# A change to a kernel

A Trainium2 kernel in raw Bass. Each change is traced through the code before it is run; then its result is given, and at the end why.

## The inputs

From the reference program:

~~~python
kernel_name = 'mk_conv_seq_d2_conv_nhwc768_r4_295d19'
~~~

The reference program's inputs, by name, type and shape:

~~~text
x: float32 [1, 48, 48, 192]
L0_conv_qkv_w: float32 [192, 576]
L0_conv_qkv_b: float32 [576]
L0_conv_proj_w: float32 [192, 192]
L0_conv_proj_b: float32 [192]
L0_conv_rel_pos_h: float32 [95, 16]
L0_conv_rel_pos_w: float32 [95, 16]
L0_conv_ln1_g: float32 [192]
L0_conv_ln1_b: float32 [192]
L0_conv_ln2_g: float32 [192]
L0_conv_ln2_b: float32 [192]
L0_conv_mlp_w1: float32 [192, 768]
L0_conv_mlp_b1: float32 [768]
L0_conv_mlp_w2: float32 [768, 192]
L0_conv_mlp_b2: float32 [192]
L1_conv_g1: float32 [192]
L1_conv_be1: float32 [192]
L1_conv_g2: float32 [192]
L1_conv_be2: float32 [192]
L1_conv_w1: float32 [8, 24, 24, 2]
L1_conv_b1: float32 [8, 24, 2]
L1_conv_w2: float32 [8, 24, 24, 2]
L1_conv_b2: float32 [8, 24, 2]
L1_conv_fc1_w: float32 [192, 768]
L1_conv_fc1_b: float32 [768]
L1_conv_fc2_w: float32 [768, 192]
L1_conv_fc2_b: float32 [192]
~~~

## The kernel

This version passes the check below. Parts that the changes do not touch are left out, as marked.

~~~python
from contextlib import ExitStack
import concourse.bass as bass
from concourse import mybir
F32 = mybir.dt.float32
F16 = mybir.dt.float16
ALU = mybir.AluOpType
ACT = mybir.ActivationFunctionType
AX = mybir.AxisListType.X
ds = bass.ds
S = 48
N = S * S
C = 192
C2 = C // 2
NH = 12
HD = C // NH
# ... lines 16 to 19 left out
NC = NT // CT
# ... lines 21 to 23 left out
KT = N // 128
QW = 2 * CW
NQ = N // QW
STEPS = NQ * KT
GS = STEPS // NQ
MP = 5
MW = 464
GT = KT // NQ
GU = GT * MP
LEAD = 15
# ... lines 34 to 56 left out
def wait_used(eng, sem, count):
    if not (isinstance(count, int) and count <= 0):
        eng.wait_ge(sem, count)
# ... lines 60 to 70 left out
    nc.vector.tensor_scalar(rstd[:, 0, :], mv[:, :, 1], EPS, None, ALU.add).then_inc(sem["var"], 1)
def norm_chunk(dve, nc, src, stats, mv, rstd, dst, sem, n, dst_free, beside_root=lambda: None):
    norm_stats(dve, nc, src, stats, mv, rstd, sem, n)
    beside_root()
    dve.wait_ge(sem["rstd"], n + 1)
    dst_free()
    for t in range(CT):
        ins = nc.vector.tensor_scalar(dst[:, t, :], src[:, t, :], mv[:, t, 0:1], rstd[:, 1, t:t + 1],
                                      ALU.subtract, ALU.mult)
    ins.then_inc(sem["out"], 1)
def norm_root(pool, nc, rstd, sem, n):
    pool.wait_ge(sem["var"], n + 1)
    nc.gpsimd.tensor_tensor(rstd[:, 1, :], rstd[:, 0, :], rstd[:, 2, :], ALU.pow).then_inc(sem["rstd"], 1)
def build(nc, d, out):
    ctx = ExitStack()
    with ctx:
        def sb(name, shape, dt=F32, where=ctx):
            return where.enter_context(nc.sbuf_tensor(name, shape, dt))
        def sem(name):
            return ctx.enter_context(nc.semaphore(name))
        def norm_sems(name):
            return {k: sem(f"{name}_{k}") for k in ("stats", "mean", "var", "rstd", "out")}
        kq_d = nc.dram_tensor("kq_d", (2, 2, C, N), F16).ap()
        qw_d = nc.dram_tensor("qw_d", (2, C, N), F16).ap()
        rel_d = nc.dram_tensor("rel_d", (2, NH, S, 2, N), F16).ap()
        m_d = nc.dram_tensor("m_d", (2, QW), F16).ap()
        u1_d = nc.dram_tensor("u1_d", (S, 2, KF, C), F32).ap()
        x3_d = nc.dram_tensor("x3_d", (N, C), F32).ap()
# ... lines 99 to 104 stand in the diff
        attn = sb("attn", [T, NT, C])
        v_all = sb("v_all", [128, NH, KT, HD])
        w_qkv = sb("w_qkv", [C2 + 1, 2, 3 * C])
        w_proj = sb("w_proj", [C2 + 1, 2, C])
        w_up = [sb("w_up0", [C2, 2, 2, HID], F16)]
        w_dn = [sb("w_dn0", [128, 2, HM, C], F16)]
        b_up = [sb(f"b_up{i}", [128, HM]) for i in range(2)]
        gain = [sb(f"gain{i}", [C2, 2]) for i in range(3)]
        shift = [sb(f"shift{i}", [C2, 2]) for i in range(3)]
        rows = sb("rows", [128, 4, C])
        ident = sb("ident", [128, 128])
        mask = sb("mask", [2 * S, 3])
        sel = sb("sel", [128, 2, HD + 1])
        dft_w = sb("dft_w", [T, 4 * KF])
        idft_w = sb("idft_w", [4 * KF, T])
        dft_h = sb("dft_h", [2 * S, 2, 2 * S])
        dft_hi = sb("dft_hi", [FP, 2 * S])
        f_w = sb("f_w", [FP, 2, FG, 2, FR])
        f_b1 = sb("f_b1", [FP, FG])
        f_b2s = sb("f_b2s", [FP, C])
        table_in = sb("table_in", [T, CT])
        with ExitStack() as r:
            qc0, kc0 = (sb(n, [128, N], F16, r) for n in ("qc0", "kc0"))
        xin = sb("xin", [T, CT, C])
        xh2 = [sb(f"xh{i}", [T, CT, C]) for i in range(2)]
        stats = sb("stats", [T, CT, 6])
        mv = sb("mv", [T, CT, 2])
        rstd = sb("rstd", [T, 3, CT])
        khlw = sb("khlw", [C2, 2, 2, 2, CW], F16)
        mx_p = sb("mx_p", [128, KT, MP])
        mx = sb("mx", [128, KT])
        mneg = sb("mneg", [GT, 128], F16)
        rden = sb("rden", [T, 2 * CT])
        half_of = sb("half_of", [2 * S, 2])
        with ExitStack() as r:
            rel = [sb(f"rel{i}", [2 * S, S, S], F32, r) for i in range(2)]
            rel_hi = [sb(f"rel_hi{i}", [2 * S, S, S], F16, r) for i in range(2)]
# ... lines 142 to 144 left out
        with ExitStack() as r:
            stage = [[sb(f"stage_{part}{i}", [2 * S, H3, N], F16, r) for part in ("hi", "lo")] for i in range(2)]
        with ExitStack() as r:
            x1 = sb("x1", [T, NT, C], F32, r)
            xnt_all = sb("xnt_all", [C2, NC, 2, 2, CW], F16, r)
            r3 = sb("r3", [T, NT, C], F32, r)
        ka = sb("ka", [128, 2, N], F16)
        qv = sb("qv", [128, 2, NV, QW], F16)
        qc1, kc1 = (sb(n, [128, N], F16) for n in ("qc1", "kc1"))
        qc, kc = (qc0, qc1), (kc0, kc1)
        spare = sb("spare", [128, 2 * N], F16)
        with ExitStack() as r:
            stage.append([sb(f"stage_{part}2", [2 * S, H3, N], F16, r) for part in ("hi", "lo")])
        with ExitStack() as r:
            q96 = [sb(f"q96_{k}", [2 * S, 2, H3, N], F16, r) for k in ("h", "w")]
            stat1 = sb("stat1", [2 * S, S, 2 * S], F16, r)
            stat = [sb("stat0", [2 * S, S, 2 * S], F16, r), stat1]
        with ExitStack() as r:
            sb("below_hi3", [128, 2 * H3 * N], F16, r)
            hi3 = sb("stage_hi3", [2 * S, H3, N], F16, r)
            sb("below_lo3", [128, H3 * N + 2 * S * S], F16, r)
            stage.append([hi3, sb("stage_lo3", [2 * S, H3, N], F16, r)])
        with ExitStack() as r:
# ... lines 168 to 172 left out
        with ExitStack() as r:
# ... lines 174 to 183 left out
        hid = sb("hid", [128, HM, 2, CW], F16)
        u_sb = sb("u_sb", [4 * KF, CT, C])
        y_sb = sb("y_sb", [T, CT, C])
        w_up.append(sb("w_up1", [C2, 2, 2, HID], F16))
        w_dn.append(sb("w_dn1", [128, 2, HM, C], F16))
# ... lines 189 to 191 left out
        ps = ctx.enter_context(nc.psum_tensor("ps", [128, 8, 512], F32))
# ... lines 193 to 218 left out
        v_ps = sem("v_ps")
        v_ok = sem("v_ok")
        k_out = [sem("k_out0"), sem("k_out1")]
        q_rows_out = [sem("q_rows_out0"), sem("q_rows_out1")]
        qw_ok = sem("qw_ok")
        kqw_out = [sem("kqw_out0"), sem("kqw_out1")]
        qh_in = [sem(f"qh_in{i}") for i in range(NC // 2)]
        qw_in = sem("qw_in")
        op_ps = sem("op_ps")
        op_hi = sem("op_hi")
        op_lo = sem("op_lo")
        q_out = [sem("q_out0"), sem("q_out1")]
        q_first = sem("q_first")
        q_rest = sem("q_rest")
        q_cols = sem("q_cols")
        onehot_k_in = [sem("onehot_k_in0"), sem("onehot_k_in1")]
        onehot_c_in = [sem("onehot_c_in0"), sem("onehot_c_in1")]
        c_in = [sem("c_in0"), sem("c_in1")]
        k_in = [sem("k_in0"), sem("k_in1")]
        qv_in = [sem("qv_in0"), sem("qv_in1")]
        q_rows_in = [sem("q_rows_in0"), sem("q_rows_in1")]
        q_wide = sem("q_wide")
        wk_ok = sem("wk_ok")
        rel_pair = sem("rel_pair")
        v_one = sem("v_one")
        at_one = sem("at_one")
        v_in = sem("v_in")
# ... lines 246 to 251 stand in the diff
        pv_ps = sem("pv_ps")
        o_ok = sem("o_ok")
        den_ok = sem("den_ok")
        at_ps = sem("at_ps")
        att_ok = sem("att_ok")
        xr_in = sem("xr_in")
        pr_ps = sem("pr_ps")
        x1_ok = sem("x1_ok")
        x1b_ok = sem("x1b_ok")
        ln2 = norm_sems("ln2")
        t2_ps = sem("t2_ps")
        xn2_ok = sem("xn2_ok")
        up0 = {k: sem(f"mlp0_{k}") for k in ("up_ps", "act", "hi", "lo", "dn_ps", "sum")}
        up1 = {k: sem(f"mlp1_{k}") for k in ("up_ps", "act", "hi", "lo", "dn_ps", "sum")}
        ln3 = norm_sems("ln3")
        h1_mul = sem("h1_mul")
        h1_ok = sem("h1_ok")
        r3_ok = sem("r3_ok")
        fw_ps = sem("fw_ps")
        u_ok = sem("u_ok")
        u_out = sem("u_out")
        f_in_ok = [sem("f_in0"), sem("f_in1")]
        fh_ps = sem("fh_ps")
        fx_ok = sem("fx_ok")
        f1_ps = sem("f1_ps")
        fa_ok = sem("fa_ok")
        f_pads = sem("f_pads")
# ... lines 279 to 303 left out
        def load_weights(eng):
            load(eng, w_proj[C2:C2 + 1, 1, :], d["L0_conv_proj_b"].rearrange("(o c) -> o c", o=1))
            load(eng, w_proj[0:C2, :, :], d["L0_conv_proj_w"].rearrange("(k p) n -> p k n", p=C2))
            for i, bu in enumerate(("L0_conv_mlp_b1", "L1_conv_fc1_b")):
# ... lines 308 to 312 left out
            for i, nm in enumerate(("L0_conv_mlp_b2", "L1_conv_g1", "L1_conv_be1", "L1_conv_fc2_b")):
# ... lines 314 to 331 left out
            for r in range(2):
                load(eng, f_w[FR:FP, :, :, r, 0:FC].rearrange("p l g c -> p (l g) c"),
                     f_w[0:FC, :, :, 1 - r, 0:FC].rearrange("p l g c -> p (l g) c"))
        def wait_consts(eng):
            eng.wait_ge(consts, ALL_CONSTS)
        ALL_CONSTS = 16 * (2 + 4 + 2 + 4 + 3 + 2 * 3 + 2 * NB + 2)
        assert GU * 6 == 2 * GS * 5
        GROUP_K = LEAD % 5 + 5
        ROW_STORES = 16 * 4
        LATE_STORES = 16 * 2 * H3
        def units(first, last):
            at = {x: [] for x in range(2 * STEPS)}
            for x in range(2 * STEPS):
                k = x // 6 * 5 + x % 6 + LEAD
                if x % 6 < 5:
                    if not (last and k // GU >= NQ - 1):
                        at[x].append(("max", k // GU + 1, k % GU))
                elif k % GU == GROUP_K and not (last and k // GU >= NQ):
                    at[x].append(("mt", k // GU, 0))
            for q in range(NQ):
                if not (first and q == 0):
                    at[2 * q * GS + 11].append(("out", q - 1, 0))
            return at
        def chunk_of(x, c):
            return x[:, ds(c, 1), :, :, :].rearrange("p o k l t -> p (o k) l t")
        def is_at(n, head):
            return isinstance(n, int) and n == head
        def units_of(n):
# ... lines 360 to 367 stand in the diff
        def units_before(n):
            return len(before) + (0 if is_at(n, 0) else n * U_HEAD - 1)
        def units_to(n, kind, group):
            return units_before(n) + [u[:2] for u in flat(n)].index((kind, group)) + 1
        FREE_BANK = 2
        M_STEP = 13
        def ring_slot(n, p, u):
            if is_at(n, NH - 1) and flat(n)[u][:2] == ("out", 1):
                return FREE_BANK
            return (len(before) + (0 if is_at(n, 0) else p * U_HEAD - 1) + u) % RING
        def s4(p, s):
            return (p * STEPS + s) % 4
        RING = 3
        assert U_HEAD % RING == 0 and MW * (MP - 1) < N <= MW * MP <= 512 * MP
        KQ_ORDER = (2, 3, 0, 1)
        POOL_TILES = 4
        AT_SLOT, PROJECT_SLOT, NORM_SLOT = 64, 72, 92
        def loads_of(n, p, q):
            return 3 * (n // 2) + (3 * p + q) // 2 + 1
        OP_ORDER = [(s, i) for tiles in (range(5), range(5, OT)) for s in (0, 2) for i in tiles]
        OP_ORDER += [(s, i) for s in (1, 3) for i in range(OT)]
        STAGE_OF = (0, 2, 1, 3)
        def op_done(s, i):
            return OP_ORDER.index((s, i)) + 1
        def operand_tiles(s, i):
            b = 2 * (OP_ORDER.index((s, i)) % 4)
            if s % 2 == 0:
                o = [x[:, :, i * OR * S:(i + 1) * OR * S].rearrange("p n (b y) -> p b n y", b=2) for x in stage[STAGE_OF[s]]]
# ... lines 396 to 400 left out
        def _(sp):
# ... lines 402 to 404 left out
            def load_q96(k, c2):
                cols = slice(2 * c2 * CW, 2 * (c2 + 1) * CW)
                for r, part in enumerate((0, 1, 0)):
                    src = (kq_d[1, part], qw_d[part])[k][:, cols].rearrange("(x m) t -> m x t", m=2 * HD)
                    dst = q96[k][2 * HD * r:2 * HD * (r + 1), :, :, cols].rearrange("p g i t -> p (g i) t")
                    sp.dma_start(dst, src).then_inc(qw_in if k else qh_in[c2], 16)
            def load_q_rows(c2):
                for c in (2 * c2, 2 * c2 + 1):
                    sp.wait_ge(q_rows_out[c % 2], 32 * (c // 2 + 1))
# ... lines 414 to 435 left out
            def store_kq(c, which):
                for i in which:
                    dst = kq_d[i // 2, :, (i % 2) * C2:(i % 2 + 1) * C2, c * CW:(c + 1) * CW]
                    sp.dma_start(dst.rearrange("l p t -> p l t"), khl[:, c % 2, i, :, :])\
                      .then_inc((k_out if i < 2 else q_rows_out)[c % 2], 16)
            for c in range(NC):
# ... lines 442 to 453 left out
                sp.wait_ge(qw_ok, c * 2 + 2)
# ... lines 455 to 462 left out
            def load_c(n, p, step=None):
                parts = [(qc[p][0:HD, :], kq_d[1, 0:1, ds(n * HD, HD), :]),
                         (kc[p][0:HD, :], kq_d[0, 0:1, ds(n * HD, HD), :])]
                for ab in range(2):
                    parts.append((qc[p][HD + ab * S:HD + (ab + 1) * S, :], rel_d[ab, ds(n, 1), :, 0, :]))
                for i, (dst, src) in enumerate(parts):
                    if step is not None:
                        sp.wait_ge(s_ps, step + i)
                    sp.dma_start(dst, src.rearrange("o p t -> (o p) t")).then_inc(c_in[p], 16)
            def load_k(n, p, step=None):
                for r, part in enumerate((0, 0, 1)):
                    if step is not None:
                        sp.wait_ge(s_ps, step + r)
                    sp.dma_start(ka[r * HD:(r + 1) * HD, p, :],
                                 kq_d[0, part:part + 1, ds(n * HD, HD), :].rearrange("o p t -> (o p) t"))\
                      .then_inc(k_in[p], 16)
            def load_qv(n, q, b, step=None):
# ... lines 480 to 485 left out
                for r, part in enumerate((0, 1, 0)):
                    sp.dma_start(qv[r * HD:(r + 1) * HD, b, 0, :],
                                 kq_d[1, part, ds(n * HD, HD), q * QW:(q + 1) * QW]).then_inc(q_rows_in[b], 16)
                parts = []
                for i in range(3):
                    r = 3 * HD
                    parts.append((v3[r:r + 2 * R3, i, :, :], rows(0, i)))
                    r += 2 * R3
                    parts.append((v3[r:r + 2 * R3, :, i, :], rows(1, i)))
                for i, (dst, src) in enumerate(parts):
# ... lines 496 to 505 left out
            def period(n, p):
                last = is_at(n, NH - 1)
                for q in range(1, NQ):
                    step = n * STEPS + (q - 1) * GS
                    load_qv(n, q, (p + q) % 2, step)
                    m_through_dram(n, p, q, units_to(n, "mt", q))
                    if q == 1 and not last:
                        load_k(n + 1, 1 - p, step + M_STEP)
                    if q == 2 and not last and not is_at(n, NH - 2):
                        load_c(n + 2, p, step + M_STEP)
                    if is_at(n, 0):
                        store_rel(3, i0=q - 1, i1=q, done=q_cols)
                    if is_at(n, 1):
                        load_mlp(q - 1, step + M_STEP + 3)
                    if is_at(n, 2) and q == 1:
                        load_weights(sp)
                    if is_at(n, 2) and q == 2:
                        load_transforms(sp)
                    if is_at(n, 3):
                        load_filters(sp, q - 1)
                    if is_at(n, 4) and q == 1:
                        swap_filters(sp)
                if last:
                    return
                load_qv(n + 1, 0, 1 - p, n * STEPS + (NQ - 1) * GS)
                m_through_dram(n + 1, 1 - p, 0, units_to(n, "mt", NQ))
                if is_at(n, 0):
# ... lines 533 to 540 left out
            def onehot_c(p):
                sp.dma_start(kc[p][HD:HD + 2 * S, :], d["c_onehot_c"]).then_inc(onehot_c_in[p], 16)
# ... lines 543 to 549 left out
            def load_first_c():
                for dst, src in ((qc, kq_d[1]), (kc, kq_d[0])):
                    sp.dma_start(dst[0][0:HD, :], src[0, 0:HD, :]).then_inc(c_in[0], 16)
            onehot_c(0)
            for c in range(2):
                sp.wait_ge(k_out[c], 32 * NC // 2)
# ... lines 556 to 559 left out
            sp.dma_start(qc[0][HD:HD + S, :], stage[0][0][0:S, 0, :]).then_inc(c_in[0], 16)
            store_rel(0, slice(N // 2, N))
            sp.wait_ge(op_lo, op_done(1, OT - 1))
            sp.dma_start(qc[0][HD + S:HD + 2 * S, :], stage[2][0][0:S, 0, :]).then_inc(c_in[0], 16)
            store_rel(1, i0=0, i1=1, done=q_first)
            sp.wait_ge(q_out[0], ROW_STORES)
            sp.wait_ge(c_in[0], 64)
# ... lines 567 to 601 left out
            def block0(c, more):
                if more:
                    load_xr(c + 1)
                if not is_at(c, 0):
# ... lines 606 to 646 left out
            def block1(c, more):
                if c + 2 < NC:
                    load_u2(c + 2)
                if not is_at(c, 0):
# ... lines 651 to 660 left out
        def _(pool):
# ... lines 662 to 669 left out
            def columns_first(c):
                wait_used(pool, kqw_out[c % 2], 32 * (c // 2))
                for i in range(2):
                    pool.wait_ge(kq_lo, 4 * c + 1 + i)
                    nc.gpsimd.tensor_copy(khlw[:, c % 2, i, :, :].rearrange("p l (w h) -> p l w h", w=S),
                                          khl[:, c % 2, 2 + i, :, :].rearrange("p l (h w) -> p l w h", w=S))\
                      .then_inc(qw_ok, 1)
# ... lines 677 to 755 left out
            def block0(c, more):
# ... lines 757 to 760 left out
                if not is_at(c, 0):
# ... lines 762 to 796 left out
        def _(act):
            act.wait_ge(exponent, 1)
            nc.scalar.activation(table_in[:, :], rstd[:, 2, :], ACT.Copy)
            act.wait_ge(first_in, FIRST)
            nc.scalar.activation(w_qkv[0:C2, :, C:2 * C], w_qkv[0:C2, :, C:2 * C], ACT.Copy, scale=SCALE)
            nc.scalar.activation(w_qkv[C2:C2 + 1, 1, C:2 * C], w_qkv[C2:C2 + 1, 1, C:2 * C], ACT.Copy,
# ... lines 803 to 819 left out
            def table_hi(i):
                act.wait_ge(rel_in[i], 16)
                nc.scalar.activation(rel_hi[i][:, :, :], rel[i][:, :, :], ACT.Copy).then_inc(rel_h16, 1)
            def table(i, e):
                act.wait_ge(rel_pair, i + 1)
                act.wait_ge(halves, 2)
                nc.scalar.activation(stat[i][:, :, e * S:(e + 1) * S], rel_hi[i][:, :, :], ACT.Copy,
                                     scale=half_of[:, e:e + 1]).then_inc(stat_done, 1)
            def high_parts(c, which):
                for j in which:
                    act.wait_ge(kq_ps, 4 * c + j + 1)
                    nc.scalar.activation(khl[:, c % 2, KQ_ORDER[j], 0, :], ps[0:C2, 2 + KQ_ORDER[j], 0:CW],
                                         ACT.Copy).then_inc(kq_hi, 1)
            for c in range(NC):
                if c == 0:
                    high_parts(0, range(2))
                if c + 1 < NC:
                    gain_bias(c + 1)
                if c in (1, 3):
                    table_hi(c // 2)
                for t in ((), (), (0,), (), (1,), (2, 3))[c]:
                    table(t // 2, t % 2)
                wait_used(act, q_rows_out[c % 2], 32 * (c // 2))
                wait_used(act, k_out[c % 2], 32 * (c // 2))
                wait_used(act, qw_ok, 2 * (c - 1))
                high_parts(c, range(2 if c == 0 else 0, 4))
            act.wait_ge(stat_done, 4)
            for tile, (s, i) in enumerate(OP_ORDER):
# ... lines 848 to 858 stand in the diff
                act.wait_ge(at_ps, c + 1)
                wait_used(act, pr_ps, c)
                nc.scalar.activation(at_t[0:C2, :, :], ps[0:C2, bank:bank + 2, 0:CW], ACT.Copy).then_inc(att_ok, 1)
            def norm_transposed(c, i, ps_sem, done, bank=4):
                act.wait_ge(ps_sem, c + 1)
                wait_used(act, x_lo, c + i * NC)
                for k in range(2):
                    nc.scalar.activation(xnt_f[:, k, :], ps[0:C2, bank + k, 0:CW], ACT.Identity,
                                         bias=shift[1 + i][:, k:k + 1], scale=gain[1 + i][:, k:k + 1])\
                      .then_inc(done, 1)
                act.wait_ge(done, 2 * c + 2)
                nc.scalar.activation(chunk_of(xnt_all, c)[:, :, 0, :], xnt_f[:, :, :], ACT.Copy).then_inc(x_hi, 1)
            def period(n, p):
                for s in range(STEPS):
                    act.wait_ge(s_ps, n * STEPS + s + 1)
                    if not (is_at(n, 0) and s < 4):
                        act.wait_ge(pv_ps, n * PAIRS + (s - 4) // 2 + 1)
                    nc.scalar.activation(prob[:, s4(p, s), :].rearrange("p (a b) -> p a b", a=2),
                                         ps[:, 3 + 2 * (s % 2):5 + 2 * (s % 2), 0:CW],
                                         ACT.Exp).then_inc(p_ok, 1)
                    if s == 1 and not is_at(n, 0):
                        out_group(n - 1, 1 - p, NQ - 1)
                    elif s % GS == 1 and s > 1:
                        out_group(n, p, s // GS - 1)
                    if is_at(n, NH - 1):
                        if s == AT_SLOT // 2 + 1:
                            attn_transposed(0, 0)
                        if s == NORM_SLOT // 2 + 1:
                            norm_transposed(0, 0, t2_ps, xn2_ok, 0)
            def out_group(n, p, q):
# ... lines 889 to 892 left out
                elif q == 1 and not is_at(n, 0):
                    act.wait_ge(unit_ps, units_to(n, "out", -1))
                elif q == 0 and not is_at(n, 0):
                    act.wait_ge(unit_ps, units_to(n - 1, "out", 1))
                nc.scalar.activation(o_sb[:, par, :], ps[:, 7, 0:CW], ACT.Copy).then_inc(o_ok, 1)
# ... lines 898 to 903 left out
            for layer in range(2):
                ins = nc.scalar.activation(f_w[FR:FP, layer, :, 0, 0:FC], f_w[FR:FP, layer, :, 0, 0:FC], ACT.Copy,
# ... lines 906 to 910 left out
            def gelus(c, i, sems, between):
                wait_used(act, sems["lo"], c * HM)
                def hi(m):
                    act.wait_ge(sems["act"], c * HM + m + 1)
                    nc.scalar.activation(hid[:, m, 0, :], hid_f[:, m, :], ACT.Copy).then_inc(sems["hi"], 1)
# ... lines 916 to 926 left out
            def spectrum(c):
                act.wait_ge(fw_ps, c + 1)
                wait_used(act, u_out, 16 * c)
                nc.scalar.activation(u_sb[:, :, :].rearrange("p (a b) c -> p a (b c)", a=2),
                                     ps[0:4 * KF, 6:8, 0:2 * C], ACT.Copy).then_inc(u_ok, 1)
# ... lines 932 to 938 left out
            for a in range(2):
                act.wait_ge(fw_ps, NC + a)
                nc.scalar.activation(u_last[:, a:CT:2, :],
                                     ps[0:4 * KF, 6 + a, 0:2 * C].rearrange("p (b c) -> p b c", b=2),
                                     ACT.Copy).then_inc(u_ok, 1)
            def f_transformed(g):
                act.wait_ge(fh_ps, g + 1)
                wait_used(act, f1_ps, g)
                nc.scalar.activation(f_x[:, :, :], ps[0:FP, 0:2, 0:FN], ACT.Copy).then_inc(fx_ok, 1)
            def f_inverse(g):
                act.wait_ge(fi_ps, g + 1)
                wait_used(act, fu_out, 32 * g)
                for a in range(2):
                    if g == G - 1:
                        act.wait_ge(fi_ps, G + a)
                    ins = nc.scalar.activation(
                        f_u[:, :, a * 2 * FC:(a + 1) * 2 * FC].rearrange("p f (g c) -> p g f c", g=2),
                        ps[0:2 * S, 6 + a, 0:FN].rearrange("p (g f c) -> p g f c", g=2, f=KG), ACT.Copy)
# ... lines 957 to 979 left out
        def _(pe):
            def mm(o, l, r, start=True, stop=True):
                return nc.tensor.matmul(o, l, r, start=start, stop=stop)
            def mm_quarters(bank, w, l, r):
                for c in range(0, 128, 32):
                    ins = nc.tensor.matmul(ps[c:c + 32, bank, 0:w], l[:, c:c + 32], r, start=True, stop=True,
                                           tile_position=(0, c))
                return ins
# ... lines 988 to 1009 left out
            for c in range(NC):
# ... lines 1011 to 1013 left out
                for j, i in enumerate(KQ_ORDER):
# ... lines 1015 to 1056 left out
            def ring_unit(n, p, unit, count, slot):
                kind, group, k = unit
                other = group // NQ % 2 if group > 0 else 0
                hp, q = (p + other) % 2, group % NQ
                if kind == "max" and is_at(n, 0) and group == NQ and k == 0:
                    pe.wait_ge(onehot_c_in[1], 16)
                if kind == "max" and q == 0 and k == 0:
                    pe.wait_ge(c_in[hp], 64 * ((n // 2) + 1 + (p if other else 0)))
                if not (isinstance(count, int) and count < RING):
                    ends = is_at(n, NH - 1) and kind == "out" and group > 0
                    pe.wait_ge(unit_ok, count - (0 if ends else RING - 1))
                if kind == "max":
                    qt, w = q * GT + k // MP, k % MP * MW
                    end = min(w + MW, N)
                    mm_quarters(slot, end - w, qc[hp][0:HD + 2 * S, qt * 128:(qt + 1) * 128],
                                kc[hp][0:HD + 2 * S, w:end]).then_inc(unit_ps, 1)
                elif kind == "mt":
                    pe.wait_ge(mx_red, n * NQ + group + 1)
                    nc.tensor.matmul(ps[0:GT, slot, 0:128], mx[:, q * GT:(q + 1) * GT], ident[:, :],
                                     start=True, stop=True, tile_position=(0, 0)).then_inc(unit_ps, 1)
                else:
                    pe.wait_ge(o_ok, n * NQ + group + 1)
                    for t in range(CT):
                        for c in range(0, T, 32):
                            ins = nc.tensor.matmul(ps[c:c + 32, slot, t * 2 * (HD + 1):(t + 1) * 2 * (HD + 1)],
                                                   o_sb[:, (NQ * p + group) % 2, t * T + c:t * T + c + 32],
                                                   sel[:, :, :].rearrange("p h c -> p (h c)"), start=True,
                                                   stop=True, tile_position=(0, c))
                    ins.then_inc(unit_ps, 1)
            def attn_transposed(c, bank=4):
                if c > 1:
                    pe.wait_ge(unit_ok, U_ALL)
                wait_used(pe, xn2_ok, 2 * c)
                transposes(attn[:, c * CT:(c + 1) * CT, :], bank).then_inc(at_ps, 1)
            def project(c, bank=6):
                pe.wait_ge(att_ok, c + 1)
                for t in range(CT):
                    for k in range(2):
                        ins = mm(ps[0:T, bank + t // 2, (t % 2) * C:(t % 2 + 1) * C],
                                 at_t[0:C2 + k, k, t * T:(t + 1) * T], w_proj[0:C2 + k, k, :],
                                 start=(k == 0), stop=(k == 1))
                ins.then_inc(pr_ps, 1)
# ... lines 1099 to 1106 stand in the diff
            def scores(n, p, s, j):
                k0, q = (s % GS) * 128, s // GS
                if j == 0 and (s >= 2 or not is_at(n, 0)):
                    pe.wait_ge(p_ok, n * STEPS + s - 1)
                v = (2 - s % GS // 6) * 3 + 2 - s % 3
                if s % GS == 0 and j == 0:
                    pe.wait_ge(q_wide, n * NQ + q + 1)
                    pe.wait_ge(qv_in[(p + q) % 2], 112 * loads_of(n, p, q))
                ins = mm_quarters(3 + 2 * (s % 2) + j, CW, ka[0:QR + 1, p, k0:k0 + 128],
                                  qv[0:QR + 1, (p + q) % 2, v, j * CW:(j + 1) * CW])
                if j == 1:
                    ins.then_inc(s_ps, 1)
            def values(n, p, s):
                q = s // GS
                pe.wait_ge(p_ok, n * STEPS + s + 2)
                if s % GS == 0 and not (is_at(n, 0) and q == 0):
                    pe.wait_ge(o_ok, n * NQ + q)
                for e in range(2):
                    for j in range(2):
                        r = 32 * (2 * e + j)
                        ins = nc.tensor.matmul(ps[r:r + 32, 7, 0:CW], v_ext[:, p, (s + e) % GS, :],
                                               prob[:, s4(p, s + e), j * CW:(j + 1) * CW],
                                               start=(s % GS == 0), stop=(s % GS == GS - 2),
                                               tile_position=(0, r))
                ins.then_inc(pv_ps, 1)
            def period(n, p):
                at, u = units_of(n), 0
                if is_at(n, 1):
                    pe.wait_ge(onehot_k_in[1], 80)
                pe.wait_ge(k_in[p], 48 * ((n // 2) + 1))
                def slot_units(x):
                    nonlocal u
                    if is_at(n, NH - 1):
# ... lines 1140 to 1148 left out
                    for unit in at[x]:
                        ring_unit(n, p, unit, units_before(n) + u, ring_slot(n, p, u))
                        u += 1
                for s in range(0, STEPS, 2):
# ... lines 1153 to 1159 left out
                    if s == 0 and not is_at(n, 0):
# ... lines 1161 to 1175 left out
            def up(c, i, sems, before_tile):
                x = chunk_of(xnt_all, c)
                def hi_products(m):
                    wait_used(pe, sems["act"], c * HM + m - 1 if m > 1 or not is_at(c, 0) else 0)
                    for k in range(2):
                        for part in range(2):
                            mm(ps[:, m % 2, 0:CW], w_up[i][:, k, part, m * 128:(m + 1) * 128], x[:, k, 0, :],
                               start=(k == 0 and part == 0), stop=False)
# ... lines 1184 to 1199 left out
            def down(c, i, sems, half_way):
                W, late = (T, (1, 3)) if i == 0 else (128, (1,))
                def hi_products(t, tiles):
                    for m in tiles:
                        for part in range(2):
                            mm(down_tile(t), hid[:, m, 0, t * W:(t + 1) * W], w_dn[i][:, part, m, :],
                               start=(m == 0 and part == 0), stop=False)
# ... lines 1207 to 1238 left out
            def block0(c, more):
                def project_next():
                    if is_at(c, 0):
                        ring_unit(NH - 1, 1, ("out", NQ - 1, 0), U_ALL - 1, FREE_BANK)
# ... lines 1243 to 1245 left out
                if is_at(c, 0):
# ... lines 1247 to 1318 left out
                    inverse(g - 1)
                layer2(g)
            stay_awake(4, 3, hid[:, 0, 0, :])
            inverse(G - 1)
            stay_awake(42, 3, hid[:, 0, 0, :])
            def inverse_w(c):
                pe.wait_ge(u2_in, 16 * (c + 1))
                wait_used(pe, x3_ok, c)
                for j in range(2):
                    ins = mm(ps[0:T, 6 + j, 0:2 * C], idft_w[:, :],
                             u_sb[:, 2 * j:2 * j + 2, :].rearrange("p t c -> p (t c)"))
                ins.then_inc(iw_ps, 1)
            def block1(c, more):
                if more:
                    inverse_w(c + 1)
                up(c, 1, up1, {})
                down(c, 1, up1, lambda: norm_transposed(c + 1, ln4, t4_ps) if more else None)
            pe.wait_ge(fu_ok, G)
            inverse_w(0)
            stay_awake(30, 3, hid[:, 0, 0, :])
            norm_transposed(0, ln4, t4_ps)
            stay_awake(8, 3, hid[:, 0, 0, :])
            chunks(block1)
        @block.vector
        def _(dve):
            def norm1(c):
                dve.wait_ge(x_in[c % 2], 16 * (c // 2 + 1))
                norm_chunk(dve, nc, xin2[c % 2], stats, mv, rstd, xh2[c % 2], ln1, c,
# ... lines 1347 to 1352 stand in the diff
                nc.vector.scalar_tensor_tensor(out=rel_hi[i][:, :, :], in0=rel_hi[i][:, :, :],
                                               scalar=mask[:, 2:3], in1=rel[i][:, :, :],
                                               op0=ALU.mult, op1=ALU.add).then_inc(rel_pair, 1)
            for c in range(NC):
                if c + 2 < NC:
                    norm1(c + 2)
                if c in (1, 3):
                    table_parts(c // 2)
                for j, i in enumerate(KQ_ORDER):
                    dve.wait_ge(kq_hi, 4 * c + j + 1)
                    lo, hi, x = khl[:, c % 2, i, 1, :], khl[:, c % 2, i, 0, :], ps[0:C2, 2 + i, 0:CW]
                    nc.vector.tensor_tensor(lo, x, hi, ALU.subtract).then_inc(kq_lo, 1)
                dve.wait_ge(v_ps, c + 1)
                for j in range(3):
                    nc.vector.tensor_copy(v_all[:, :, ds(c * 3 + j, 1), :].rearrange("p n o c -> p n (o c)"),
                                          ps[:, 6 + j // 2, (j % 2) * C:(j % 2 + 1) * C]
                                          .rearrange("p (n c) -> p n c", c=HD)).then_inc(v_ok, 1)
            dve.wait_ge(stat_done, 4)
            for tile, (s, i) in enumerate(OP_ORDER):
                dve.wait_ge(op_hi, tile + 1)
                (out_hi, out_lo), x = operand_tiles(s, i)
                nc.vector.tensor_tensor(out_lo, x, out_hi, ALU.subtract).then_inc(op_lo, 1)
            for c in range(2):
                dve.wait_ge(k_out[c], 32 * NC // 2)
                dve.wait_ge(q_rows_out[c], 32 * NC // 2)
            def lo_of_input(c, i):
                dve.wait_ge(x_hi, i * NC + c + 1)
                x = chunk_of(xnt_all, c)
                nc.vector.tensor_tensor(x[:, :, 1, :], xnt_f[:, :, :], x[:, :, 0, :], ALU.subtract).then_inc(x_lo, 1)
            def projected(c, bank=6, beside_root=lambda: None):
                dve.wait_ge(pr_ps, c + 1)
                dve.wait_ge(xr_in, 16 * (c + 1))
                x1_c = x1[:, ds(c * CT, CT), :]
                nc.vector.tensor_tensor(x1_c.rearrange("p (a b) c -> p a (b c)", a=2), ps[0:T, bank:bank + 2, 0:2 * C],
                                        xin[:, :, :].rearrange("p (a b) c -> p a (b c)", a=2),
                                        ALU.add).then_inc(x1_ok, 1)
# ... lines 1389 to 1397 stand in the diff
                        wait_used(dve, mx_red, 0 if is_at(n, 0) and group < NQ else n * NQ + group - 2)
                    nc.vector.tensor_reduce(mx_p[:, q * GT + k // MP, k % MP:k % MP + 1], ps[:, slot, 0:min(MW, N - k % MP * MW)], AX,
                                            ALU.max).then_inc(unit_ok, 1)
                    if k == GU - 1:
                        dve.wait_ge(unit_ok, count + 1)
                        nc.vector.tensor_reduce(mx[:, q * GT:(q + 1) * GT], mx_p[:, q * GT:(q + 1) * GT, :], AX,
                                                ALU.max).then_inc(mx_red, 1)
                elif kind == "mt":
                    if not (is_at(n, 0) and group == 0):
                        dve.wait_ge(m_out, 16 * (n * NQ + group))
                    nc.vector.tensor_scalar(mneg[:, :], ps[0:GT, slot, 0:128], -1.0, None,
                                            ALU.mult).then_inc(unit_ok, 1)
                else:
                    o = ps[0:T, slot, 0:2 * CT * (HD + 1)].rearrange("p (t h c) -> p h t c", h=2, c=HD + 1)
                    r = rden[:, :].rearrange("p (h t) -> p h t", h=2)
                    head = n - 1 if group < 0 else n
                    dve.wait_ge(unit_ok, count)
                    nc.vector.reciprocal(r, o[:, :, :, HD]).then_inc(den_ok, 1)
                    dve.wait_ge(den_ok, n * NQ + group + 1)
                    a = attn[:, 2 * CT * q:2 * CT * (q + 1), ds(head * HD, HD)]
                    nc.vector.tensor_tensor(a.rearrange("p (h t) c -> p h t c", h=2), o[:, :, :, 0:HD],
                                            r.unsqueeze(3).to_broadcast([T, 2, CT, HD]),
                                            ALU.mult).then_inc(unit_ok, 1)
            def period(n, p):
                for u, unit in enumerate(flat(n)):
# ... lines 1423 to 1430 stand in the diff
                period(2 * i, 0)
                period(2 * i + 1, 1)
            period(NH - 2, 0)
            period(NH - 1, 1)
            lo_of_input(0, 0)
            ring_unit(NH - 1, 1, ("out", NQ - 1, 0), U_ALL - 1, FREE_BANK)
            wait_consts(dve)
            def mlp_sum(c, sems, res_ok, free):
                dve.wait_ge(sems["dn_ps"], c + 1)
                dve.wait_ge(res_ok, c + 1)
                free()
                nc.vector.scalar_tensor_tensor(out=y_sb[:, :, :].rearrange("p (a b) c -> p a (b c)", a=2),
                                               in0=ps[0:T, 2:4, 0:2 * C], scalar=1 / WS,
                                               in1=x1[:, ds(c * CT, CT), :].rearrange("p (a b) c -> p a (b c)", a=2),
                                               op0=ALU.mult, op1=ALU.add).then_inc(sems["sum"], 1)
            def lo_of_hidden(c, sems, tiles):
                for m in tiles:
                    dve.wait_ge(sems["hi"], c * HM + m + 1)
                    nc.vector.tensor_tensor(hid[:, m, 1, :], hid_f[:, m, :], hid[:, m, 0, :],
                                            ALU.subtract).then_inc(sems["lo"], 1)
            def last_norm():
                x1_c = x1[:, (NC - 1) * CT:NC * CT, :]
                dve.wait_ge(x1b_ok, NC)
                dve.wait_ge(r3_ok, NC - 1)
                for a in range(2):
                    dve.wait_ge(up0["dn_ps"], NC + a)
                    nc.vector.scalar_tensor_tensor(out=y_sb[:, a:CT:2, :], in0=ps[0:T, 2 + 2 * a:4 + 2 * a, a * C:(a + 1) * C],
                                                   scalar=1 / WS, in1=x1_c[:, a:CT:2, :],
# ... lines 1459 to 1606 left out
def kernel(**inputs):
# ... lines 1608 to 1624 left out
    d = {k: nc.dram_tensor(f"in_{k}", a.shape, mybir.dt.from_np(a.dtype), kind="ExternalInput").ap()
         for k, a in arrays.items()}
    out = nc.dram_tensor("out_0", (N, C), F32, kind="ExternalOutput").ap()
# ... lines 1628 to 1630 left out
~~~

## The check

Each version is built for the chip and then run in the instruction-level simulator with its race detector on. The run must end, and the outputs must be finite and agree with the reference within bounds. A version can fail by a data race, a semaphore race, a deadlock, NaN or inf, wrong values, a read of memory that it has not written, or a refusal by the build. The simulator fills memory that was never written with NaN and refuses most reads of bytes that still belong to an earlier tile.

## Change 1, to the kernel above

~~~diff
--- before.py
+++ after.py
@@ -99,6 +99,8 @@
         u2_d = nc.dram_tensor("u2_d", (S, 2, KF, C), F32).ap()
         with ExitStack() as r:
             khl = sb("khl", [C2, 2, 4, 2, CW], F16, r)
+        with ExitStack() as r:
+            mcopy = sb("mcopy", [128, 3, 3, MW], F16, r)
         with ExitStack() as r:
             x3t = sb("x3t", [128, 2, 3, C], F32, r)
             y_o = sb("y_o", [128, 3, C], F32, r)
@@ -246,6 +248,11 @@
         unit_ps = sem("unit_ps")
         unit_ok = sem("unit_ok")
         mx_red = sem("mx_red")
+        mx_neutral = sem("mx_neutral")
+        copy_ps = sem("copy_ps")
+        copy_ok = sem("copy_ok")
+        pair_max = sem("pair_max")
+        pair_red = sem("pair_red")
         m_out = sem("m_out")
         s_ps = sem("s_ps")
         p_ok = sem("p_ok")
@@ -360,8 +367,26 @@
             return units(is_at(n, 0), is_at(n, NH - 1))
         def flat(n):
             return [u for x in range(2 * STEPS) for u in units_of(n)[x]]
-        before = [("max", 0, k) for k in range(GU)] + [("max", 1, k) for k in range(LEAD)]
-        before.insert(GU + 1, ("mt", 0, 0))
+        before, copied, steps, reds = [], [], [], []
+        for i in range(GT + LEAD // MP):
+            group, t = i // GT, i % GT
+            folds = [("fold", (i, 0)), ("fold", (i, 1)), ("fold", (i, 2))]
+            for k in (0, 1, 3, 2, 4) if i else (3, 0, 1, 2, 4):
+                if k < 3:
+                    steps.append(("copy", len(copied)))
+                    copied.append((group, t * MP + k))
+                    continue
+                last = (group, t, k) == (0, GT - 1, MP - 1)
+                if last:
+                    reds += folds
+                for unit in [("max", group, t * MP + k)] + [("mt", 0, 0)] * ((group, t, k) == (1, 0, 3)):
+                    steps.append(("unit", len(before)))
+                    reds.append(("unit", len(before)))
+                    before.append(unit)
+                if not last:
+                    reds += folds[:1] if k == 3 else folds[1:]
+                    folds = folds[1:]
+        TILES = len(copied) // 3
         U_HEAD = len(flat(1))
         U_ALL = len(before) + len(flat(0)) + (NH - 2) * U_HEAD + len(flat(NH - 1)) + 1
         PAIRS = STEPS // 2
@@ -848,11 +873,25 @@
                 act.wait_ge(op_ps, tile + 1)
                 out_hi, x = operand_tiles(s, i)
                 nc.scalar.activation(out_hi[0], x, ACT.Copy).then_inc(op_hi, 1)
+            for c in range(2):
+                act.wait_ge(k_out[c], 32 * NC // 2)
+                act.wait_ge(q_rows_out[c], 32 * NC // 2)
+            act.wait_ge(qw_ok, 2 * NC)
+            def copy_scores(i):
+                act.wait_ge(copy_ps, i + 1)
+                wait_used(act, pair_red, i // 3 - 2)
+                nc.scalar.activation(mcopy[:, i // 3 % 3, i % 3, :], ps[:, 3 + i % 4, 0:MW], ACT.Copy).then_inc(copy_ok, 1)
+            for i in range(3 * GT):
+                copy_scores(i)
             act.wait_ge(unit_ok, before.index(("mt", 0, 0)) + 1)
             act.dma_start(m_d[0].rearrange("(k t) -> k t", t=128), mneg[:, :]).then_inc(m_out, 16)
+            for i in range(3 * GT, 3 * GT + 2):
+                copy_scores(i)
             act.wait_ge(m_out, 16)
             act.dma_start(qv[QR:QR + 1, 0, :, :],
                           m_d[0:1, :].unsqueeze(1).to_broadcast([1, NV, QW])).then_inc(qv_in[0], 16)
+            for i in range(3 * GT + 2, 3 * TILES):
+                copy_scores(i)
             act.wait_ge(q_first, 32)
             act.wait_ge(q_rest, 32)
             def attn_transposed(c, bank=4):
@@ -1099,8 +1138,19 @@
             def norm_transposed(c, norm, done, bank=4):
                 pe.wait_ge(norm["out"], c + 1)
                 transposes(xh2[0], bank).then_inc(done, 1)
-            for u, unit in enumerate(before):
-                ring_unit(0, 0, unit, u, u % RING)
+            def copied_scores(i):
+                group, k = copied[i]
+                wait_used(pe, copy_ok, i - 3)
+                qt, w = group * GT + k // MP, k % MP * MW
+                mm_quarters(3 + i % 4, MW, qc[0][0:HD + 2 * S, qt * 128:(qt + 1) * 128],
+                            kc[0][0:HD + 2 * S, w:w + MW]).then_inc(copy_ps, 1)
+            pe.wait_ge(c_in[0], 64)
+            for kind, i in steps:
+                if kind == "copy":
+                    copied_scores(i)
+                else:
+                    ring_unit(0, 0, before[i], i, i % RING)
+            pe.wait_ge(copy_ok, 3 * TILES)
             pe.wait_ge(v_one, 1)
             pe.wait_ge(onehot_k_in[0], 80)
             pe.wait_ge(sel_in, 16)
@@ -1347,6 +1397,7 @@
                            lambda: wait_used(dve, t1_ps, c - 1))
             norm1(0)
             norm1(1)
+            nc.vector.memset(mx_p[:, 0:2 * GT, :], -3.0e38).then_inc(mx_neutral, 1)
             def table_parts(i):
                 dve.wait_ge(rel_h16, i + 1)
                 dve.wait_ge(halves, 1)
@@ -1389,9 +1440,20 @@
                 dve.wait_ge(x1_ok, c + 1)
                 norm_chunk(dve, nc, x1_c, stats, mv, rstd, xh2[0], ln2, c,
                            lambda: wait_used(dve, t2_ps, c), beside_root)
+            def folded(i, part):
+                x = mcopy[:, i % 3, :, :]
+                if part < 2:
+                    dve.wait_ge(copy_ok, 3 * i + part + 2)
+                    wait_used(dve, pair_max, 2 * i + part)
+                    nc.vector.tensor_tensor(x[:, 0, :], x[:, 0, :], x[:, part + 1, :], ALU.max).then_inc(pair_max, 1)
+                else:
+                    dve.wait_ge(pair_max, 2 * i + 2)
+                    nc.vector.tensor_reduce(mx_p[:, i, 0:1], x[:, 0, :], AX, ALU.max).then_inc(pair_red, 1)
             def ring_unit(n, p, unit, count, slot):
                 kind, group, k = unit
                 q = group % NQ
+                if is_at(n, 0) and group < 2 and kind == "max" and k == GU - 1:
+                    dve.wait_ge(pair_red, TILES if group else GT)
                 dve.wait_ge(unit_ps, count + 1)
                 if kind == "max":
                     if k == 0:
@@ -1423,8 +1485,12 @@
                     if is_at(n, NH - 1) and unit[:2] == ("out", 1):
                         projected(0, 0)
                     ring_unit(n, p, unit, units_before(n) + u, ring_slot(n, p, u))
-            for u, unit in enumerate(before):
-                ring_unit(0, 0, unit, u, u % RING)
+            dve.wait_ge(mx_neutral, 1)
+            for kind, i in reds:
+                if kind == "fold":
+                    folded(*i)
+                else:
+                    ring_unit(0, 0, before[i], i, i % RING)
             period(0, 0)
             period(1, 1)
             for i in range(1, NH // 2 - 1):
~~~

### Trace

1. Hunks in order.
 - Allocation: `mcopy` [128,3,3,464] F16, in its own closed `ExitStack` after `khl`'s.
 - Semaphores: `mx_neutral`, `copy_ps`, `copy_ok`, `pair_max`, `pair_red`.
 - Lists: `before` is rebuilt with `copied`, `steps`, `reds`, `folds`, `TILES`.
 - ACT: waits on `k_out`, `q_rows_out`, `qw_ok`; `copy_scores` reads PSUM banks 3 to 6 and writes `mcopy`, interleaved with the `m_d` store and load.
 - PE: `copied_scores` writes banks 3 to 6; the loop runs over `steps`; a final wait on `copy_ok`.
 - DVE: memset of `mx_p[:, 0:12, :]`.
 - DVE: `folded`, and a `pair_red` wait inside `ring_unit`.
 - DVE: the loop runs over `reds`.

2. Constants. S=48 gives N=2304 and C2=96. The six-entry tuple indexed by `c` gives NC=6, so CW=384, QW=768, NQ=3. KT=18, STEPS=54, GS=18, GT=6, GU=30, LEAD=15.

3. `mcopy` space and aliasing. It needs 3*3*464*2 = 8352 bytes per partition. `khl` needs 2*4*2*384*2 = 12288 bytes in a closed stack just before it, and `attn` after it takes 24*192*4 = 18432 bytes (T=96, NT=24, CT=4). With each scope closed, all start at one base, so no total grows. Can `khl` still be in use when ACT writes `mcopy`? ACT waits `k_out[c]` and `q_rows_out[c]` at 32*6//2 = 96, which is three chunks of two stores at 16 per parity, all of them. The stores read both parts, so DVE's low parts have landed. Pool's reads are covered by `qw_ok` at 12, two per chunk. The overlay closes on those waits. `attn` is written only by "out" units, later on DVE than the folds.

4. The lists for the first tile, i=0: group=0, t=0, `folds` = [f0, f1, f2], order (3,0,1,2,4).
 - k=3: `last` is false. `steps` and `reds` get unit 0. Then `reds += folds[:1] if k == 3 else folds[1:]` adds f0, and `folds = folds[1:]` leaves [f1, f2].
 - k=0,1,2: copies 0, 1, 2 go to `steps`; `continue`.
 - k=4: `reds` gets unit 1. The same line takes the else branch: `folds[1:]` of [f1, f2] is [f2].
 So `reds` begins unit 0, f0, unit 1, f2. Fold ("fold", (0,1)) is absent.

5. Is f1 added anywhere else? The only other append is `if last: reds += folds`, taken for (0,5,4), i=5. There `folds` is [f1, f2] of tile 5, so tile 5 is complete: f0 after k=3, then f1, f2, then its last unit. A middle tile, i=3, order (0,1,3,2,4): k=3 adds f0, k=4 adds f2 only. The last, i=8, behaves the same. Eight of nine tiles lack part 1.

6. What the missing fold does. In `folded(0, 0)`: `dve.wait_ge(copy_ok, 3 * i + part + 2)` is a wait for 2; `wait_used(dve, pair_max, 0)` emits nothing; the maximum raises `pair_max` to 1. Next comes unit 1. Then `folded(0, 2)` runs `dve.wait_ge(pair_max, 2 * i + 2)`, a wait for 2. The increments of `pair_max` are the single `.then_inc(pair_max, 1)` in the `part < 2` branch, executed by DVE itself. `pair_max` is declared by this diff, so no unchanged line raises it. The next instruction that would raise it, `folded(1, 0)`, stands behind this wait in DVE's own stream. It cannot be passed.

7. Does the program get that far? PE needs `c_in[0]` at 64, the count SP also waits for, from two row loads and two stage loads at 16 each. It then issues unit 0 (slot 0), copies 0, 1, 2 (banks 3, 4, 5) and unit 1 (slot 1). ACT copies 0, 1, 2: `wait_used(act, pair_red, i // 3 - 2)` has a negative count and emits nothing, and `copy_ok` reaches 3. DVE waits `mx_neutral` at 1, raised by its memset. It reduces unit 0, runs f0, reduces unit 1 and stops at f2 with `pair_max` at 1.

8. Spread of the stop. ACT's copy 9 has i//3-2 = 1 and waits for `pair_red` 1, raised only by f2, so ACT stops after nine copies. PE's units wait for `unit_ok` `count - 2`: unit 3 needs 1, unit 4 needs 2, unit 5 needs 3. DVE has given only 2, so PE stops at unit 5 at the latest. PE, ACT and DVE never reach their periods. The wait is on a computed number rather than a slot, and the hang holds on every schedule.

9. Remaining places: unit counts. `before` now has 2*9+1 = 19 entries against 46 before; 19 % 3 = 46 % 3 = 1. `U_HEAD` is 90+3+3 = 96, a multiple of 3. `units(True, …)` starts at k=15 of group 1, tile 3, and the 9 early tiles are group 0's six and group 1's first three. `TILES` = 27//3 = 9. This closes.

10. `mx_p` columns. Units with k%MP of 3 and 4 write columns 3 and 4, widths 464 and 448. A fold writes column 0, and columns 1 and 2 keep the memset value -3.0e38, finite in F32. `if k == GU - 1` for group 0 waits `pair_red` at 6. If all folds ran, the reduce would be sound.

11. PSUM banks at the start of the copies. Copy 0 writes bank 3 while the last operand tiles, on bank pairs 0/1 to 6/7, may still be read by DVE. `c_in[0]` at 64 implies only `op_done(1, OT - 1)`, before the s=3 tiles. PE waits that would settle this stand in left-out lines. No verdict is drawn. Between copies, `wait_used(pe, copy_ok, i - 3)` frees bank 3+i%4 exactly: copy 4 waits for 1 and reuses bank 3 after copy 0 is read. At the end, `pe.wait_ge(copy_ok, 3 * TILES)` guards banks 3 to 6 before the scores.

12. Operand legality. ACT reads PSUM F32 and writes SBUF F16; DVE's maximum has two SBUF inputs that both start at partition 0; no Pool instruction or DMA touches PSUM. For `mcopy` reuse, copy 9 writes slot 0 again only after `pair_red` 1. Nothing here points to a refusal.

13. Weighing. The certain fault is the double trimming of `folds`: f1 is dropped for every tile but i=5, and DVE waits for a second `pair_max` that only its own later instructions could give. A bank overlap at the first copies is only an open question in unseen lines. The forecast is a hang at the first tile's fold part 2.

Verdict before the run: it deadlocks (chance of passing: 3 in 100).

### Result

The version deadlocked.

~~~text
DeadlockException: Deadlock detected!
simulate(): machine quiescent with 43 timeline(s) still parked — deadlock:
  core 0 I-1290: parked on SemWait { wait: SyncWait { sync_type: semaphore, id: 164, ant_name: Some("q_rows_in1"), wait_mode: sem_ge_imm, wait_value: Some(48), wait_reg: None }, receive_overhead_ns: 35 }
  core 0 I-1795: parked on SemWait { wait: SyncWait { sync_type: semaphore, id: 175, ant_name: Some("copy_ps"), wait_mode: sem_ge_imm, wait_value: Some(10), wait_reg: None }, receive_overhead_ns: 4 }
  core 0 I-197: parked on SemWait { wait: SyncWait { sync_type: semaphore, id: 179, ant_name: Some("m_out"), wait_mode: sem_ge_imm, wait_value: Some(16), wait_reg: None }, receive_overhead_ns: 0 }
  core 0 I-20921: parked on SemWait { wait: SyncWait { sync_type: semaphore, id: 177, ant_name: Some("pair_max"), wait_mode: sem_ge_imm, wait_value: Some(2), wait_reg: None }, receive_overhead_ns: 7 }
  core 0 I-4879: parked on SemWait { wait: SyncWait { sync_type: semaphore, id: 172, ant_name: Some("unit_ok"), wait_mode: sem_ge_imm, wait_value: Some(3), wait_reg: None }, receive_overhead_ns: 29 }
[cut]
~~~

## Trying a fix

Steps 4 to 6 found this. DVE's `pair_max` wait for 2 is `folded(0, 2)`; PE's `unit_ok` wait for 3 is unit 5, leaving ACT at `copy_ps` 10. The repair must supply part 1 of every tile by ending the second trim of `folds`. The message is cut.

~~~diff
--- before.py
+++ after.py
@@ -385,5 +385,5 @@
                     before.append(unit)
                 if not last:
-                    reds += folds[:1] if k == 3 else folds[1:]
+                    reds += folds[:1] if k == 3 else folds
                     folds = folds[1:]
         TILES = len(copied) // 3
~~~

After k=3 the list holds parts 1 and 2, and k=4 now adds both, so `pair_max` reaches `2 * i + 2` and `pair_red` reaches 6 and then 9, as the later waits ask. No storage or semaphore changes. The remaining risk is the one the hang hid: copies into banks 4 to 6 may meet DVE's last `op_lo` reads, if the left-out PE waits cover only the lower banks. A pass is still more likely than not. Chance of passing: 80 in 100.

The patched version passed the check.

The run confirms that adding both remaining parts lets every wait be met, and it showed no race at the copies' banks; the patched version was not run on a chip. The patch cures the fault and keeps the whole change. The waits that come with the eight restored folds are the ones that `folded` already holds for part 1. The forecast's bank risk rested on left-out PE waits and did not show. The hang had not kept the first copies from running: PE issued copies 0 to 8, over all of banks 3 to 6, before it parked at unit 5. The `if last` branch already added all remaining folds, so no other printed place needs mending.

## Why change 1 failed

The deciding rule comes from the code: a wait whose only missing increment lies later in the same in-order stream is never met. Before the change, DVE's `max` and `mt` units ahead of the periods came from one list written in full, and no `pair_max` wait existed. The Trainium skill's guide to debugging hangs lists unsatisfiable semaphore waits as a cause, so a chip would hang too; not run.

The trace in hindsight. Steps 4 to 6 decided it, and PE's stop in step 8 holds too.

Step 8 is false in one place: "ACT's copy 9 has i//3-2 = 1 and waits for `pair_red` 1 ... so ACT stops". `copy_scores(9)` first executes `act.wait_ge(copy_ps, i + 1)`. PE has issued only copies 0 to 8 before unit 5, so ACT parks there and never reaches the `pair_red` wait. That ACT stops after nine copies is right; only the wait that stops it is named wrongly.

Step 11 left the first copies against the last operand tiles open because PE waits are left out. The patched version keeps those lines and passes, so the simulator found no race there; the chip is not settled by that.

To carry over. When a change builds an instruction order from a list that is sliced and trimmed in a loop, write out the emitted sequence for one ordinary tile and the special one. Then count the increments issued before each wait on the engine that raises its own semaphore.
